# Reordering of the attention inner step on the tensor and vector engines: scores, cross-chunk products, masking and normalisation

A Trainium2 kernel in raw Bass, reviewed for correctness before it was run.

## The reference

~~~python
import numpy as np
import jax
import jax.numpy as jnp
def _softmax(x, axis=-1):
    return jax.nn.softmax(x, axis=axis)
def _gelu(x):
    return jax.nn.gelu(x, approximate=True)
def _silu(x):
    return jax.nn.silu(x)
def _sigmoid(x):
    return jax.nn.sigmoid(x)
def _layernorm(x, axis=-1, eps=1e-05):
    m = jnp.mean(x, axis=axis, keepdims=True)
    v = jnp.var(x, axis=axis, keepdims=True)
    return (x - m) / jnp.sqrt(v + eps)
def _scatter_add(tgt, idx, src, axis=0):
    return tgt.at[idx].add(src)
def _segment_sum(src, seg, n):
    return jax.ops.segment_sum(src, seg, n)
kernel_name = 'mk_seq_postln_d1_jaxref_r8_594410'
def setup_inputs(seed: int=0):
    np.random.seed(seed)
    _w = jnp.asarray
    def _L0_attn_setup():
        import jax, jax.numpy as jnp
        import numpy as np
        B, T, D = (1, 256, 128)
        H, DH, DV, DF = (16, 64, 64, 512)
        EPS_LN = 1e-05
        EPS_DEN = 1e-06
        def _layernorm(x, g, b):
            m = jnp.mean(x, axis=-1, keepdims=True)
            v = jnp.mean((x - m) ** 2, axis=-1, keepdims=True)
            return (x - m) / jnp.sqrt(v + EPS_LN) * g + b
        def _phi(x):
            return jax.nn.elu(x) + 1.0
        def _linear_attention(x, Wq, Wk, Wv, Wo):
            b, t, d = x.shape
            Q = _phi((x @ Wq).reshape(b, t, H, DH)).transpose(0, 2, 1, 3)
            K = _phi((x @ Wk).reshape(b, t, H, DH)).transpose(0, 2, 1, 3)
            V = (x @ Wv).reshape(b, t, H, DV).transpose(0, 2, 1, 3)
            KV = jnp.einsum('bhti,bhtj->bhtij', K, V)
            S = jnp.cumsum(KV, axis=2)
            z = jnp.cumsum(K, axis=2)
            num = jnp.einsum('bhti,bhtij->bhtj', Q, S)
            den = jnp.maximum(jnp.einsum('bhti,bhti->bht', Q, z), EPS_DEN)[..., None]
            out = (num / den).transpose(0, 2, 1, 3).reshape(b, t, H * DV)
            return out @ Wo
        key = jax.random.key(seed)
        ks = jax.random.split(key, 8)
        s = 0.02
        return {'x': jax.random.normal(ks[0], (B, T, D), dtype=jnp.float32), 'ln1_g': jnp.ones((D,), jnp.float32), 'ln1_b': jnp.zeros((D,), jnp.float32), 'Wq': jax.random.normal(ks[1], (D, H * DH), jnp.float32) * s, 'Wk': jax.random.normal(ks[2], (D, H * DH), jnp.float32) * s, 'Wv': jax.random.normal(ks[3], (D, H * DV), jnp.float32) * s, 'Wo': jax.random.normal(ks[4], (H * DV, D), jnp.float32) * s, 'ln2_g': jnp.ones((D,), jnp.float32), 'ln2_b': jnp.zeros((D,), jnp.float32), 'Wf1': jax.random.normal(ks[5], (D, DF), jnp.float32) * s, 'Wf2': jax.random.normal(ks[6], (DF, D), jnp.float32) * s}
    _L0_attn_in = _L0_attn_setup()
    def _L0_ffn_setup():
        import jax, jax.numpy as jnp
        import numpy as np
        B, S, H, F, E, K = (4, 256, 128, 512, 8, 2)
        key = jax.random.key(seed)
        ks = jax.random.split(key, 4)
        sc = lambda d: 1.0 / np.sqrt(d)
        return {'x': jax.random.normal(ks[0], (B, S, H), jnp.float32), 'gate_w': jax.random.normal(ks[1], (H, E), jnp.float32) * sc(H), 'gate_b': jnp.zeros((E,), jnp.float32), 'w1': jax.random.normal(ks[2], (E, H, F), jnp.float32) * sc(H), 'b1': jnp.zeros((E, F), jnp.float32), 'w2': jax.random.normal(ks[3], (E, F, H), jnp.float32) * sc(F), 'b2': jnp.zeros((E, H), jnp.float32)}
    _L0_ffn_in = _L0_ffn_setup()
    _d = {'L0_attn_x': _L0_attn_in['x'], 'L0_attn_ln1_g': _L0_attn_in['ln1_g'], 'L0_attn_ln1_b': _L0_attn_in['ln1_b'], 'L0_attn_Wq': _L0_attn_in['Wq'], 'L0_attn_Wk': _L0_attn_in['Wk'], 'L0_attn_Wv': _L0_attn_in['Wv'], 'L0_attn_Wo': _L0_attn_in['Wo'], 'L0_attn_ln2_g': _L0_attn_in['ln2_g'], 'L0_attn_ln2_b': _L0_attn_in['ln2_b'], 'L0_attn_Wf1': _L0_attn_in['Wf1'], 'L0_attn_Wf2': _L0_attn_in['Wf2'], 'L0_ffn_gate_w': _L0_ffn_in['gate_w'], 'L0_ffn_gate_b': _L0_ffn_in['gate_b'], 'L0_ffn_w1': _L0_ffn_in['w1'], 'L0_ffn_b1': _L0_ffn_in['b1'], 'L0_ffn_w2': _L0_ffn_in['w2'], 'L0_ffn_b2': _L0_ffn_in['b2']}
    _x0 = _d['L0_attn_x']
    _d['L0_attn_x'] = jax.random.normal(jax.random.fold_in(jax.random.key(seed), 1), (8, 512, 128), dtype=_x0.dtype)
    del _x0
    return _d
def reference(L0_attn_x, L0_attn_ln1_g, L0_attn_ln1_b, L0_attn_Wq, L0_attn_Wk, L0_attn_Wv, L0_attn_Wo, L0_attn_ln2_g, L0_attn_ln2_b, L0_attn_Wf1, L0_attn_Wf2, L0_ffn_gate_w, L0_ffn_gate_b, L0_ffn_w1, L0_ffn_b1, L0_ffn_w2, L0_ffn_b2):
    def _L0_attn_ref(x, ln1_g, ln1_b, Wq, Wk, Wv, Wo, ln2_g, ln2_b, Wf1, Wf2):
        import jax, jax.numpy as jnp
        import numpy as np
        B, T, D = (1, 256, 128)
        H, DH, DV, DF = (16, 64, 64, 512)
        EPS_LN = 1e-05
        EPS_DEN = 1e-06
        def _layernorm(x, g, b):
            m = jnp.mean(x, axis=-1, keepdims=True)
            v = jnp.mean((x - m) ** 2, axis=-1, keepdims=True)
            return (x - m) / jnp.sqrt(v + EPS_LN) * g + b
        def _phi(x):
            return jax.nn.elu(x) + 1.0
        def _linear_attention(x, Wq, Wk, Wv, Wo):
            b, t, d = x.shape
            Q = _phi((x @ Wq).reshape(b, t, H, DH)).transpose(0, 2, 1, 3)
            K = _phi((x @ Wk).reshape(b, t, H, DH)).transpose(0, 2, 1, 3)
            V = (x @ Wv).reshape(b, t, H, DV).transpose(0, 2, 1, 3)
            KV = jnp.einsum('bhti,bhtj->bhtij', K, V)
            S = jnp.cumsum(KV, axis=2)
            z = jnp.cumsum(K, axis=2)
            num = jnp.einsum('bhti,bhtij->bhtj', Q, S)
            den = jnp.maximum(jnp.einsum('bhti,bhti->bht', Q, z), EPS_DEN)[..., None]
            out = (num / den).transpose(0, 2, 1, 3).reshape(b, t, H * DV)
            return out @ Wo
        x = x + _linear_attention(_layernorm(x, ln1_g, ln1_b), Wq, Wk, Wv, Wo)
        h = _layernorm(x, ln2_g, ln2_b)
        x = x + jax.nn.gelu(h @ Wf1, approximate=False) @ Wf2
        return x
    def _L0_ffn_ref(x, gate_w, gate_b, w1, b1, w2, b2):
        import jax, jax.numpy as jnp
        import numpy as np
        B, S, H, F, E, K = (4, 256, 128, 512, 8, 2)
        Bb, Ss, Hh = x.shape
        xf = x.reshape(-1, Hh)
        gate = jax.nn.softmax(xf @ gate_w + gate_b)
        topv, topi = jax.lax.top_k(gate, K)
        topv = topv / topv.sum(-1, keepdims=True)
        combine = (jax.nn.one_hot(topi, gate.shape[-1], dtype=xf.dtype) * topv[..., None]).sum(1)
        def body(acc, p):
            w1e, b1e, w2e, b2e, ce = p
            h = jax.nn.relu(xf @ w1e + b1e)
            y = h @ w2e + b2e
            return (acc + y * ce[:, None], None)
        acc0 = jnp.zeros_like(xf)
        out, _ = jax.lax.scan(body, acc0, (w1, b1, w2, b2, combine.T))
        return out.reshape(Bb, Ss, Hh)
    x = L0_attn_x
    x = _layernorm(x + _L0_attn_ref(x, L0_attn_ln1_g, L0_attn_ln1_b, L0_attn_Wq, L0_attn_Wk, L0_attn_Wv, L0_attn_Wo, L0_attn_ln2_g, L0_attn_ln2_b, L0_attn_Wf1, L0_attn_Wf2), axis=-1)
    x = _layernorm(x + _L0_ffn_ref(x, L0_ffn_gate_w, L0_ffn_gate_b, L0_ffn_w1, L0_ffn_b1, L0_ffn_w2, L0_ffn_b2), axis=-1)
    return x
_drawn_inputs = setup_inputs
def setup_inputs(seed=0):
    import zlib
    import numpy as np
    out = dict(_drawn_inputs(seed))
    spreads = {'L0_attn_ln1_g': (1.0, 0.6),
     'L0_attn_ln1_b': (0.0, 0.317),
     'L0_attn_ln2_g': (1.0, 0.587),
     'L0_attn_ln2_b': (0.0, 0.351),
     'L0_ffn_gate_b': (0.0, 0.1),
     'L0_ffn_b1': (0.0, 0.1),
     'L0_ffn_b2': (0.0, 0.1)}
    factors = {'L0_attn_Wq': 66.408, 'L0_attn_Wk': 22.733}
    for name, (base, spread) in spreads.items():
        noise = np.random.default_rng([zlib.crc32(name.encode()), seed]).standard_normal(out[name].shape)
        drawn = base * np.exp(spread * noise) if base else spread * noise
        out[name] = jnp.asarray(drawn.astype(out[name].dtype))
    for name, factor in factors.items():
        out[name] = (out[name] * factor).astype(out[name].dtype)
    return out
~~~

## The kernel before

This version passed the check below.

Parts that the change does not touch are left out, as marked.

~~~python
from contextlib import ExitStack
import concourse.bass as bass
from concourse import mybir
F32 = mybir.dt.float32
F32R = mybir.dt.float32r
BF16 = mybir.dt.bfloat16
U32 = mybir.dt.uint32
I32 = mybir.dt.int32
ALU = mybir.AluOpType
ACT = mybir.ActivationFunctionType
AX = mybir.AxisListType
P = 128
B, T, D = 8, 512, 128
CH = T // P
H, DH = 16, 64
PAIRS = H // 2
DV1 = DH + 1
NF = 4
F = NF * P
E = 8
TOKENS = B * T
EPS_LN = 1e-5
EPS_DEN = 1e-6
WIDE = 2 * P
REGION = TOKENS + WIDE
PAIR_ROWS = 2 * TOKENS
ROW = 132
TILES = 39
RING = 8
YRING = 6
EARLY = 17
DUMMY = TILES - PAIR_ROWS // WIDE
PAD_DEST = PAIR_ROWS
DUMMY_DEST = PAD_DEST + E * WIDE
WORK = 19
RESULTS = DUMMY_DEST + E * WIDE
TWO_ROWS = 2 * T * (B - 2)
SETTLED = TWO_ROWS // WIDE + E - 1
UNITS = [(b, 0, CH) for b in range(B - 2)] + [(b, c, CH // 2) for b in (B - 2, B - 1) for c in (0, CH // 2)]
TURN = list(range(10))
BY_PE = list(range(2, 10))
READ = 8
def build(nc, x_d, ln1_g, ln1_b, wq_d, wk_d, wv_d, wo_d, ln2_g, ln2_b, wf1_d, wf2_d,
          gate_w, gate_b, w1_d, b1_d, w2_d, b2_d, out_d):
    rows_d = nc.dram_tensor("routed_rows", (E * REGION + DUMMY * WIDE, ROW), F32, kind="Internal").ap()
    res_d = nc.dram_tensor("expert_results", (RESULTS, D), F32, kind="Internal").ap()
    x3_d = nc.dram_tensor("moe_input", (TOKENS, D), F32, kind="Internal").ap()
    with ExitStack() as ctx:
        def sb(name, shape, dt=F32):
            return ctx.enter_context(nc.sbuf_tensor(name, shape, dt))
        def sem(name):
            return ctx.enter_context(nc.semaphore(name))
        wq = [sb(f"wq_{k}", [P, H * DH], F32R) for k in ("hi", "lo")]
        wk = [sb(f"wk_{k}", [P, H * DH], F32R) for k in ("hi", "lo")]
        wv = [sb(f"wv_{k}", [P, H * DH], F32R) for k in ("hi", "lo")]
        wo = [sb(f"wo_{k}", [P, PAIRS * D], F32R) for k in ("hi", "lo")]
        wf1 = [sb(f"wf1_{k}", [P, F], F32R) for k in ("hi", "lo")]
        wf2 = [sb(f"wf2_{k}", [P, F], F32R) for k in ("hi", "lo")]
# ... lines 59 to 76 left out
        PARTS = [(0, 0, P), (1, 0, P), (2, 0, 512), (0, P, 1024), (1, P, 1024), (2, 512, 1024)]
# ... lines 78 to 119 left out
        MS = TOKENS // WIDE
        gt32 = take(E * MS).rearrange("p (e m) -> p e m", e=E)
        REST = TILES - EARLY
        le = take(EARLY * E, ring_end).rearrange("p (t e) -> p t e", e=E)
        assert SETTLED + RING == TILES and spot[0] <= 11 * T
        le2 = take(REST * 2 * E, 12 * T).rearrange("p (t e) -> p t e", e=2 * E)
        assert spot[0] <= 13 * T
# ... lines 127 to 184 left out
        def ps(name, n):
            return ctx.enter_context(nc.psum_tensor(name, [P, n * 512], F32))
# ... lines 187 to 199 left out
        q_mm, k_mm, v_mm, sc_mm, kt_mm, u_mm, o_mm, ot_mm, wo_mm = (
            sem(n) for n in ("q_mm", "k_mm", "v_mm", "sc_mm", "kt_mm", "u_mm", "o_mm", "ot_mm", "wo_mm"))
        q_relu, q_exp, k_relu, k_exp, v_sb, kt_sb, ot_hi, yT_sb = (
            sem(n) for n in ("q_relu", "q_exp", "k_relu", "k_exp", "v_sb", "kt_sb", "ot_hi", "yT_sb"))
        q_phi, k_phi, a_msk, s_part, s_sb, o_den, o_sb, ot_lo = (
            sem(n) for n in ("q_phi", "k_phi", "a_msk", "s_part", "s_sb", "o_den", "o_sb", "ot_lo"))
# ... lines 206 to 227 left out
        CST_ALL = 14
        PLAN_ROWS = 13
        PLAN_EARLY = PLAN_ROWS + 4
        PLAN_CLASSES = PLAN_EARLY + 5
        PLAN_PADS = PLAN_CLASSES + 2
        PLAN_DONE = PLAN_PADS + 16
        HALF = NF // 2
        TP_STEPS = 4
        RK_STEPS = 5
# ... lines 237 to 252 left out
        def _(sp):
# ... lines 254 to 299 left out
            sp.wait_ge(sct, 16 * 2 * CH * (B - 2))
            sp.wait_ge(k_phi, PAIRS * B)
            for t in range(EARLY - 1):
                load_tile(t)
# ... lines 304 to 337 left out
        def _(pe):
            def split3(out, w, wcols, m, mcols, first=True, last=True):
                pe.matmul(out, w[0][:, wcols], m[0][:, mcols], start=first, stop=False)
                pe.matmul(out, w[1][:, wcols], m[0][:, mcols], start=False, stop=False)
                return pe.matmul(out, w[0][:, wcols], m[1][:, mcols], start=False, stop=last)
            def blk(c, n=P):
                return slice(c * n, (c + 1) * n)
            ALLT = slice(0, T)
            def turn(out, src):
                for c in range(CH):
                    mm = pe.transpose(out[:, blk(c)], src(c), ident[:, :])
                return mm
            def q_proj(par, p):
                split3(bkA[:, :], wq, blk(p), hT[par], ALLT).then_inc(q_mm, 1)
            def k_proj(par, p):
                split3(bkB[:, :], wk, blk(p), hT[par], ALLT).then_inc(k_mm, 1)
            def v_proj(par, half, c, bk=bkE):
                h, out = hT[par], bk[:, :]
                pe.matmul(out, h[0][:, blk(c)], wv[0][:, blk(half, 512)], start=True, stop=False)
                pe.matmul(out, h[1][:, blk(c)], wv[0][:, blk(half, 512)], start=False, stop=False)
                pe.matmul(out, h[0][:, blk(c)], wv[1][:, blk(half, 512)], start=False, stop=True).then_inc(v_mm, 1)
            def front_t(b):
                pe.wait_ge(ln_x[0], b + 1)
                turn(bkB, lambda c: xln[:, c, :]).then_inc(f1_mm, 1)
            def otr(g):
                pe.wait_ge(o_sb, g + 1)
                turn(bkF, lambda c: on[:, c, :]).then_inc(ot_mm, 1)
            def wo_acc(g):
                p = g % PAIRS
                pe.wait_ge(ot_lo, g + 1)
                if p == 0 and g > 0:
                    pe.wait_ge(yT_sb, g // PAIRS)
                split3(bkY[:, :], wo, blk(p), oT, ALLT, first=(p == 0), last=(p == PAIRS - 1)).then_inc(wo_mm, 1)
            def y_t(b, out):
                pe.wait_ge(yT_sb, b + 1)
                turn(out, lambda c: colT[:, blk(c)]).then_inc(yt_mm, 1)
            def h2_t(b, out):
                pe.wait_ge(ln_x[1], b + 1)
                turn(out, lambda c: x1[:, c, :]).then_inc(h2_mm, 1)
            def ffn1(b, f, out):
                if f == 0:
                    pe.wait_ge(h2_lo, b + 1)
                split3(out[:, :], wf1, blk(f), h2T, ALLT).then_inc(ff1_mm, 1)
            def ffn2(b, out):
                for f in range(NF):
                    pe.wait_ge(g_lo, b * NF + f + 1)
                    g = [gT[0][:, f, :], gT[1][:, f, :]]
                    mm = split3(out[:, :], wf2, blk(f), g, ALLT, first=(f == 0), last=(f == NF - 1))
                mm.then_inc(ff2_mm, 1)
            def y2_t(b, out):
                pe.wait_ge(y2_sb, b + 1)
                turn(out, lambda c: colT[:, blk(c)]).then_inc(y2_mm, 1)
            def x3_t(b, out):
                pe.wait_ge(ln_x[2], b + 1)
                turn(out, lambda c: routed[:, c, 0, 0:D]).then_inc(x3_mm, 1)
            def gate(b, out):
                pe.wait_ge(x3T_sb, b + 1)
                for c in range(CH):
                    mm = pe.matmul(out[:, blk(c, E)], colT[:, blk(c)], gw[:, :], start=True, stop=True)
                mm.then_inc(gate_mm, 1)
            def ranks(b, out):
                pe.wait_ge(tp, (b + 1) * TP_STEPS)
                flat = chosen[:, :, :].rearrange("p c e -> p (c e)")
                pe.matmul(out[:, 0:CH * E], before[:, :], flat, start=True, stop=False)
                for c in range(1, CH):
                    pe.matmul(out[:, c * E:CH * E], ones_b[:, :], flat[:, 0:(CH - c) * E], start=False,
                              stop=(c == CH - 1))
                for c in range(CH):
                    mm = pe.matmul(out[:, CH * E:(CH + 1) * E], ones_b[:, :], chosen[:, c, :], start=(c == 0),
                                   stop=(c == CH - 1))
                mm.then_inc(rank_mm, 1)
            HEADS = [slice(h * DH, (h + 1) * DH) for h in range(2)]
            def columns(g):
                b, p = g // PAIRS, g % PAIRS
                pe.wait_ge(kt_sb, g + 1)
                pe.wait_ge(v_sb, 2 * CH * b + (CH if p < PAIRS // 2 else 2 * CH))
                for c in range(CH - 1):
                    for h, hs in enumerate(HEADS):
                        mm = pe.matmul(bkC[hs, blk(c, DV1)], ktok[:, c, hs],
                                       va[:, c, 2 * p + h, :], start=True, stop=True)
                mm.then_inc(u_mm, 1)
                pe.wait_ge(a_msk, g + 1)
                for c in range(CH):
                    for h in range(2):
                        for rows in HEADS:
                            pe.matmul((bkG, bkH)[h][rows, blk(c, DV1)], am[h][:, c, rows],
                                      va[:, c, 2 * p + h, :], start=(c == 0), stop=False)
            def across(g):
                cur = g % 2
                pe.wait_ge(s_sb, g + 1)
                for c in range(1, CH):
                    if c == 2 and g + 1 < B * PAIRS:
                        pe.wait_ge(v_sb, min(CH + g + 1, 2 * CH * B))
                    for n, rows in enumerate(HEADS):
                        for h, hs in enumerate(HEADS):
                            mm = pe.matmul((bkG, bkH)[h][rows, blk(c, DV1)], qT[cur][hs, blk(2 * c + n, DH)],
                                           state[hs, c - 1, :], start=False, stop=(c == CH - 1))
                mm.then_inc(o_mm, 1)
            def scores(g):
                cur = g % 2
                for c in range(CH):
                    for n, rows in enumerate(HEADS):
                        for h, hs in enumerate(HEADS):
                            mm = pe.matmul((bkE, bkF)[h][rows, blk(c)], kT[cur][hs, blk(2 * c + n, DH)],
                                           qT[cur][hs, blk(c)], start=True, stop=True)
                mm.then_inc(sc_mm, 1)
            def keys_t(g):
                for c in range(CH - 1):
                    mm = pe.transpose(bkC[:, blk(c)], kT[g % 2][:, blk(c)], ident[:, :])
                mm.then_inc(kt_mm, 1)
            def a_free(g):
                pe.wait_ge(q_phi, min(g + 2, B * PAIRS))
            def b_free(g):
                pe.wait_ge(k_phi, min(g + 2, B * PAIRS))
            def step(b, p):
                g = b * PAIRS + p
                first, last = b == 0, b == B - 1
                nxt = g + 1 < B * PAIRS
                npar, np_ = (g + 1) // PAIRS % 2, (g + 1) % PAIRS
                if g > 0:
                    columns(g - 1)
                    if p == 2 and not first:
                        a_free(g - 1)
                        y_t(b - 1, bkA)
                    if p == 3 and not last:
                        b_free(g - 1)
                        front_t(b + 1)
                    across(g - 1)
                if g == 0:
                    pe.wait_ge(k_phi, 1)
                if g > 1:
                    pe.wait_ge(ot_lo, g - 1)
                if p == 4 and not first:
                    pe.wait_ge(gelu_sb, b * NF)
                scores(g)
                if p != 3:
                    keys_t(g)
                if not first:
                    if p == 3:
                        h2_t(b - 1, bkC)
                    if p == 5:
                        y2_t(b - 1, bkB)
                    if p == 6:
                        x3_t(b - 1, bkB)
                if p == 1 and g > 1:
                    wo_acc(g - 2)
                if nxt:
                    a_read = {2: [(x1_sb, b)], 5: [(y2_sb, b)], 7: [(lg_sb, b)]}.get(p, [])
                    if p == 0 and b > 1:
                        a_read = [(cnt_sb, b)]
                    for what, count in a_read:
                        if not first:
                            pe.wait_ge(what, count)
                    if g == 0:
                        pe.wait_ge(wlo, 5)
                    q_proj(npar, np_)
                if p in (5, 6):
                    wo_acc(g - 2)
                if nxt:
                    if p == 3 and not last:
                        pe.wait_ge(h32_sb, b + 2)
                    b_read = {5: [(s3_sb, b)], 6: [(x3T_sb, b)]}.get(p, [])
                    for what, count in b_read:
                        if not first:
                            pe.wait_ge(what, count)
                    k_proj(npar, np_)
                if g == 2:
                    pe.wait_ge(wof_lo, 1)
                if g > 1 and p not in (1, 5, 6):
                    wo_acc(g - 2)
                if p == 3:
                    if not first:
                        pe.wait_ge(h232_sb, b)
                    keys_t(g)
                pe.wait_ge(a_msk, g + 1)
                if g == 0:
                    pe.wait_ge(wlo, 6)
                if p < CH:
                    v_proj(b % 2, 1, p)
                elif not last:
                    pe.wait_ge(h_lo, b + 2)
                    v_proj(1 - b % 2, 0, p - CH)
                if g > 0:
                    otr(g - 1)
                if not first:
                    if p == 3:
                        a_free(g)
                        ffn1(b - 1, 0, bkA)
                        b_free(g)
                        ffn1(b - 1, 1, bkB)
                        pe.wait_ge(v_sb, CH + g + 1)
                        ffn1(b - 1, 2, bkE)
                        pe.wait_ge(ot_lo, g)
                        ffn1(b - 1, 3, bkF)
                    if p == 4:
                        a_free(g)
                        ffn2(b - 1, bkA)
                    if p == 6:
                        a_free(g)
                        gate(b - 1, bkA)
                    if p == 7 and not last:
                        a_free(g)
                        ranks(b - 1, bkA)
            pe.wait_ge(cst, 2)
            front_t(0)
            pe.wait_ge(cst, CST_ALL)
            pe.wait_ge(h_lo, 1)
            pe.wait_ge(wlo, 1)
            q_proj(0, 0)
            pe.wait_ge(wlo, 2)
            k_proj(0, 0)
            pe.wait_ge(wlo, 3)
            for c in range(CH):
                v_proj(0, 0, c, (bkC, bkE, bkF, bkG)[c])
            pe.wait_ge(v_sb, CH)
            for b in range(B):
                for p in range(PAIRS):
                    step(b, p)
            X, L, Y, R, S = bank[0], bank[2:4], bank[5:7], bank[1], bank[7]
            def expert(t):
                return pe.value_load(tile_e[0:1, t:t + 1], min_val=0, max_val=E - 1)
            def rows_t(t):
                n = t % RING
                if t >= 1:
                    pe.wait_ge(xt_lo, t)
                pe.wait_ge(ld_xg[n], 16 * (t // RING + 1))
# ... lines 564 to 566 left out
            def layer1(t):
# ... lines 568 to 571 left out
                for f in range(NF):
                    if t >= 1 and f % HALF == 0:
                        pe.wait_ge((ht_a, ht_v)[f // HALF], t)
                    out = L[f // 2][:, blk(f % 2, WIDE)]
# ... lines 576 to 609 left out
            pe.wait_ge(plan, PLAN_ROWS)
            g_last = B * PAIRS - 1
            columns(g_last)
            e = {0: expert(0)}
            ranks(B - 2, bkB)
            wo_acc(g_last - 1)
            across(g_last)
            rows_t(0)
            otr(g_last)
# ... lines 619 to 674 left out
        def _(act):
            def copy(out, src):
                return act.activation(out, src, ACT.Copy)
            def y_copy(b):
                act.wait_ge(wo_mm, PAIRS * (b + 1))
                copy(colT, bkY[:, :]).then_inc(yT_sb, 1)
            def front_scale(b, reuse):
# ... lines 682 to 729 left out
            def v_copy(n, half, c, bk=bkE):
                act.wait_ge(v_mm, n)
                copy(va[:, c, half * 8:(half + 1) * 8, 0:DH],
                     bk[:, :].rearrange("p (h j) -> p h j", h=8)).then_inc(v_sb, 1)
            def step(b, p):
                g = b * PAIRS + p
                first, last = b == 0, b == B - 1
                nxt = g + 1 < B * PAIRS
                if not first:
                    if p == 4:
# ... lines 740 to 745 left out
                    if p == 7:
                        gate_exp(b - 1)
                if p == 3 and not last:
                    front_scale(b + 1, True)
                    front_high(b + 1, 1 - b % 2)
                if p != 3:
                    ktok_copy(g)
                if p == 1 and not first:
                    y_copy(b - 1)
                if p == 3 and not first:
                    scale2(b - 1, bkC)
                if nxt:
                    q_exps(g + 1)
                if p == 3 and not first:
                    h2_copy(b - 1)
                if nxt:
# ... lines 762 to 770 left out
                if p == 3:
                    ktok_copy(g)
                if last and p >= CH:
                    act.wait_ge(plan, PLAN_ROWS)
                    for t in (2 * (p - CH), 2 * (p - CH) + 1):
# ... lines 776 to 783 left out
            act.dma_start(cols[:, 3:4], ln2_b.rearrange("(p o) -> p o", o=1)).then_inc(ld_gate, 16)
            act.dma_start(w_in[3].rearrange("p (t n) -> p t n", t=PAIRS),
                          wo_d.rearrange("(t p) n -> p t n", p=P)).then_inc(ld_wo, 16)
            act.dma_start(gw[:], gate_w).then_inc(ld_gate, 16)
# ... lines 788 to 809 left out
            for b in range(B):
                for p in range(PAIRS):
                    step(b, p)
            X, L, R, S = bank[0], bank[2:4], bank[1], bank[7]
# ... lines 814 to 825 left out
            def w1_stage(t):
                if t >= 2:
                    act.wait_ge(l1_mm, NF * (t - 1))
                copy(w1_now[t % 2][1][:, :], w1[1][:, bass.ds(e[t] * F, F)]).then_inc(w1_now_lo, 1)
                if READ <= t + 1 < TILES and t + 1 != EARLY:
                    e[t + 1] = expert(t + 1)
            def weigh(t):
# ... lines 833 to 855 left out
            rows_hi(0)
            ot_high(B * PAIRS - 1)
            rows_hi(1)
            act.wait_ge(ld_w2_b1, 32)
# ... lines 860 to 924 left out
        def _(dve):
# ... lines 926 to 987 left out
                                  gb[:, :].unsqueeze(1).broadcast_to([P, CH, E]), ALU.add
                                  ).then_inc(lg_sb, 1)
                dve.wait_ge(lg_sb, b + 1)
                dve.tensor_reduce(lmax[:, :], lg[:, :, :], AX.X, ALU.max).then_inc(lg_st, 1)
                dve.wait_ge(lg_st, 2 * b + 1)
                dve.tensor_tensor(lg[:, :, :], lg[:, :, :], lmax[:, :].unsqueeze(2).broadcast_to([P, CH, E]),
                                  ALU.subtract).then_inc(lg_st, 1)
            def top2(b):
                apart(dve)
                dve.wait_ge(ex_sb, b + 1)
                for c in range(CH):
                    ins = dve.max(top[:, c, :], pe_[:, c, :])
                ins.then_inc(tp, 1)
                apart(dve)
                dve.wait_ge(tp, TP_STEPS * b + 1)
                for c in range(CH):
                    ins = dve.max_index(topi[:, c, :], top[:, c, :], pe_[:, c, :])
                dve.tensor_tensor(wsum[:, :], top[:, :, 0], top[:, :, 1], ALU.add).then_inc(tp, 1)
                dve.wait_ge(tp, TP_STEPS * b + 2)
                dve.reciprocal(wsum[:, :], wsum[:, :])
                for k in range(2):
                    ins = dve.tensor_tensor(onehot[:, k, :, :],
                                            topi[:, :, k:k + 1].broadcast_to([P, CH, E]),
                                            iota_e[:, :].unsqueeze(1).broadcast_to([P, CH, E]), ALU.is_equal)
                ins.then_inc(tp, 1)
                dve.wait_ge(tp, TP_STEPS * b + 3)
                dve.tensor_tensor(routed[:, :, :, D + 1], top[:, :, 0:2],
                                  wsum[:, :].unsqueeze(2).broadcast_to([P, CH, 2]), ALU.mult)
                dve.tensor_tensor(chosen[:, :, :], onehot[:, 0, :, :], onehot[:, 1, :, :], ALU.add).then_inc(tp, 1)
            def place(b, src):
                dve.wait_ge(rank_mm, b + 1)
                dve.tensor_tensor(rank[:, :, :], src[:, 0:CH * E].rearrange("p (c e) -> p c e", c=CH),
                                  base[:, :].unsqueeze(1).broadcast_to([P, CH, E]), ALU.add).then_inc(rk, 1)
                dve.tensor_copy(routed[:, :, :, D].bitcast(U32), dest[:, :, :]).then_inc(rk, 1)
                dve.wait_ge(rk, RK_STEPS * b + 1)
                dve.tensor_tensor(base[:, :], src[:, CH * E:(CH + 1) * E], base[:, :], ALU.add).then_inc(cnt_sb, 1)
                dve.tensor_tensor(prod[:, :, :, :], onehot[:, :, :, :],
                                  rank[:, :, :].unsqueeze(1).broadcast_to([P, 2, CH, E]), ALU.mult).then_inc(rk, 1)
                dve.wait_ge(rk, RK_STEPS * b + 2)
                dve.tensor_scalar(dest[:, :, :], dest[:, :, :], float(2 * T), None, ALU.add).then_inc(rk, 1)
                dve.wait_ge(rk, RK_STEPS * b + 3)
                dve.tensor_reduce(slot_f[:, :, :], prod[:, :, :, :], AX.X, ALU.add).then_inc(rk, 1)
                dve.wait_ge(rk, RK_STEPS * b + 5)
                dve.tensor_copy(slot[:, :, :], slot_f[:, :, :]).then_inc(rt_sb, 1)
            def phi(out, pre, e):
                return dve.scalar_tensor_tensor(out=out, in0=pre[:, :], scalar=0.0, in1=e, op0=ALU.max, op1=ALU.add)
            def q_phis(g, gp):
                dve.wait_ge(q_exp, g + 1)
                phi(qT[gp], bkA, e_q).then_inc(q_phi, 1)
            def k_phis(g, gp):
                dve.wait_ge(k_exp, g + 1)
                phi(kT[gp], bkB, e_k).then_inc(k_phi, 1)
            def ot_low(g):
                dve.wait_ge(ot_hi, g + 1)
                low(oT[1][:, :], bkF[:, :], oT[0][:, :]).then_inc(ot_lo, 1)
            def mask(g):
                dve.wait_ge(sc_mm, g + 1)
                dve.tensor_tensor(am_all, sc_banks.rearrange("p (x s) -> p x s", s=P),
                                  causal[:, :].unsqueeze(1).broadcast_to([P, 2 * CH, P]), ALU.mult).then_inc(a_msk, 1)
            def normalise(g):
                dve.wait_ge(o_mm, g + 1)
                o4 = o_banks.rearrange("p (h x) -> p h x", h=2)[:, :, 0:CH * DV1].rearrange(
                    "p h (c j) -> p h c j", c=CH)
                den4 = den[:, :].rearrange("p (h c) -> p h c", h=2)
                dve.tensor_scalar(den4, o4[:, :, :, DH], EPS_DEN, None, ALU.max).then_inc(o_den, 1)
                dve.wait_ge(o_den, 2 * g + 1)
                dve.reciprocal(rden[:, :], den[:, :]).then_inc(o_den, 1)
                dve.wait_ge(o_den, 2 * g + 2)
                dve.tensor_tensor(on.rearrange("p c (h j) -> p h c j", h=2), o4[:, :, :, 0:DH],
                                  rden[:, :].rearrange("p (h c) -> p h c", h=2).unsqueeze(3).broadcast_to(
                                      [P, 2, CH, DH]), ALU.mult).then_inc(o_sb, 1)
            def states(g):
                dve.wait_ge(u_mm, g + 1)
                for c in range(CH - 1):
                    u = bkC[:, c * DV1:(c + 1) * DV1]
                    if c == 0:
                        ins = dve.tensor_copy(state[:, 0, :], u)
                    else:
                        ins = dve.tensor_tensor(state[:, c, :], u, state[:, c - 1, :], ALU.add)
                    if c < CH - 2:
                        ins.then_inc(s_part, 1)
                        dve.wait_ge(s_part, 2 * g + c + 1)
                ins.then_inc(s_sb, 1)
            def w1_low(e):
                dve.wait_ge(w1hi, e + 1)
                low(w1[1][:, e * F:(e + 1) * F], stage[:, e % 2, :], w1[0][:, e * F:(e + 1) * F]).then_inc(w1lo, 1)
            def step(b, p):
                g = b * PAIRS + p
                first, last = b == 0, b == B - 1
                nxt = g + 1 < B * PAIRS
                if g > 0:
                    states(g - 1)
                if g > 1 and p != 4:
                    ot_low(g - 2)
                if not first:
                    if p == 0 and b > 1:
                        place(b - 2, bkA)
                    if p == 2:
                        residual1(b - 1, bkA)
                    if p == 3:
                        norm2(b - 1)
                    if p == 4:
                        g_high(b - 1, (0, 1))
                    if p == 6:
                        norm3(b - 1)
                    if p == 7:
                        logits(b - 1, bkA)
                if g > 0:
                    normalise(g - 1)
                mask(g)
                if last:
                    if p == 0:
                        plan_full_tiles()
                    if p == 1:
                        plan_experts()
                    if p == 3:
                        plan_rows()
                    if p >= CH:
                        for t in (2 * (p - CH), 2 * (p - CH) + 1):
                            e[t] = expert(t)
                    if p == 6:
                        plan_bounds()
                if not first:
                    if p == 5:
                        residual2(b - 1, bkB)
                        stats2(b - 1)
                    if p == 7:
                        top2(b - 1)
                    if p == 2:
                        stats1(b - 1)
                    if p == 4:
                        g_high(b - 1, (2, 3))
                if p == 0 and first:
                    front_stats(1)
                if p == 4 and first:
                    w1_low(b)
                if p == 5 and first:
                    front_stats(2)
                if p == 1 and not last:
                    front_apply(b + 1)
                if nxt:
                    q_phis(g + 1, (g + 1) % 2)
                if p == 3 and not first:
                    low2(b - 1)
                if nxt:
                    k_phis(g + 1, (g + 1) % 2)
                if p == 3 and not last:
                    front_low(b + 1, 1 - b % 2)
                if p == 3:
                    ot_low(g - 1)
                if p == 4 and not first:
                    w1_low(b)
                    if b + 2 < B:
                        front_stats(b + 2)
            planned = [0]
            def then(ins):
                planned[0] += 1
                ins.then_inc(plan, 1)
                dve.wait_ge(plan, planned[0])
            def tiles_by_expert(rows, out):
                then(dve.tensor_tensor(gt32[:, :, :], rows[:, :].unsqueeze(2).broadcast_to([P, E, MS]),
                                       m32[:, :].unsqueeze(1).broadcast_to([P, E, MS]), ALU.is_gt))
                then(dve.tensor_reduce(out, gt32[:, :, :], AX.X, ALU.add))
            def experts_of(lt, n, upto, weight):
                eb = [P, n, upto.shape[-1]]
                then(dve.tensor_tensor(lt, upto.unsqueeze(1).broadcast_to(eb),
                                       tidx[:, 0:n].unsqueeze(2).broadcast_to(eb), ALU.is_le))
                then(dve.tensor_reduce(en[:, 0:n], lt, AX.X, ALU.add))
                then(dve.tensor_tensor(lt, lt, weight.unsqueeze(1).broadcast_to(eb), ALU.mult))
            def rows_of(lt, at, n):
                then(dve.tensor_reduce(cx[:, 0:n], lt, AX.X, ALU.add))
                then(dve.tensor_tensor(cx[:, 0:n], tidx[:, 0:n], cx[:, 0:n], ALU.subtract))
                if at > 0:
                    then(dve.tensor_scalar(cx[:, 0:n], cx[:, 0:n], start[:, 0:1], float(WIDE), ALU.add, ALU.mult))
                    then(dve.tensor_scalar(second[:, 0:n], en[:, 0:n], float(E), -float(E), ALU.is_ge, ALU.mult))
                    then(dve.tensor_tensor(en[:, 0:n], en[:, 0:n], second[:, 0:n], ALU.add))
                else:
                    then(dve.tensor_scalar(cx[:, 0:n], cx[:, 0:n], float(WIDE), None, ALU.mult))
                then(dve.scalar_tensor_tensor(out=tile_r[:, at:at + n], in0=en[:, 0:n], scalar=float(REGION),
                                              in1=cx[:, 0:n], op0=ALU.mult, op1=ALU.add))
                then(dve.tensor_scalar(tile_e[:, at:at + n], en[:, 0:n], float(E - 1), None, ALU.min))
            def plan_full_tiles():
                then(dve.scalar_tensor_tensor(out=cnt6[:, :], in0=iota_e[:, :], scalar=-float(REGION), in1=base[:, :],
                                              op0=ALU.mult, op1=ALU.add))
                then(dve.tensor_scalar(cnt[:, :], cnt6[:, :], -float(WIDE - 1), None, ALU.add))
                tiles_by_expert(cnt, nt[:, :])
                then(dve.tensor_tensor_scan(ntc[:, :], one_e[:, 0:E], nt[:, :], 0.0, ALU.mult, ALU.add))
            def plan_experts():
                experts_of(le, EARLY, ntc[:, :], nt[:, :])
            def plan_rows():
                rows_of(le, 0, EARLY)
                assert planned[0] == PLAN_ROWS
            def plan_bounds():
                then(dve.tensor_tensor(low_c[:, :], ntc[:, :], nt[:, :], ALU.subtract))
                then(dve.tensor_scalar(low_c[:, :], low_c[:, :], float(EARLY), None, ALU.min))
                then(dve.tensor_scalar(high_c[:, :], ntc[:, :], float(EARLY), None, ALU.min))
                then(dve.tensor_tensor(start[:, 0:E], high_c[:, :], low_c[:, :], ALU.subtract))
                assert planned[0] == PLAN_EARLY
            def plan_classes():
                tiles_by_expert(cnt6, start[:, E:2 * E])
# ... lines 1188 to 1213 left out
            def v_first(c, bk):
                dve.wait_ge(v_mm, c + 1)
                dve.tensor_copy(va[:, c, 0:8, 0:DH], bk[:, :].rearrange("p (h j) -> p h j", h=8)).then_inc(v_sb, 1)
            front_stats(0)
            front_apply(0)
# ... lines 1219 to 1231 left out
            for b in range(B):
                for p in range(PAIRS):
                    step(b, p)
            X, L, Y, R, S = bank[0], bank[2:4], bank[5:7], bank[1], bank[7]
# ... lines 1236 to 1239 left out
            def w1_stage(t):
                if t >= 2:
                    dve.wait_ge(l1_mm, NF * (t - 1))
                dve.tensor_copy(w1_now[t % 2][0][:, :], w1[0][:, bass.ds(e[t] * F, F)]).then_inc(w1_now_hi, 1)
                if READ <= t + 1 < TILES and t + 1 != EARLY:
                    e[t + 1] = expert(t + 1)
            def hidden_relu(t):
# ... lines 1247 to 1292 left out
            def unit_shift(u):
                n = UNITS[u][2]
                dve.wait_ge(c_r, TURN.index(u) + 1)
                dve.scalar_tensor_tensor(out=u_nmr[:, u, 0:n], in0=u_mv[:, u, 0:n, 0], scalar=-1.0, in1=u_rs[:, u, 0:n],
                                         op0=ALU.mult, op1=ALU.mult).then_inc(c_nm, 1)
            g_last = B * PAIRS - 1
            ot_low(g_last - 1)
            states(g_last)
            normalise(g_last)
# ... lines 1302 to 1304 left out
            rows_lo(0)
            ot_low(g_last)
            w1_stage(1)
            rows_lo(1)
# ... lines 1309 to 1397 left out
        def _(pool):
# ... lines 1399 to 1476 left out
            def sequence(b):
                def paced(c):
                    if b > 1:
                        pool.wait_ge(sc_mm, b * PAIRS + c + 1)
                        scatter_chunk(b - 2, c)
                paced(0)
# ... lines 1483 to 1540 left out
_INS = ["L0_attn_x", "L0_attn_ln1_g", "L0_attn_ln1_b", "L0_attn_Wq", "L0_attn_Wk", "L0_attn_Wv", "L0_attn_Wo",
        "L0_attn_ln2_g", "L0_attn_ln2_b", "L0_attn_Wf1", "L0_attn_Wf2", "L0_ffn_gate_w", "L0_ffn_gate_b",
        "L0_ffn_w1", "L0_ffn_b1", "L0_ffn_w2", "L0_ffn_b2"]
def kernel(**inputs):
# ... lines 1545 to 1549 left out
    for name in _INS:
        a = np.ascontiguousarray(inputs[name])
        arrays[f"in_{name}"] = a
        args.append(nc.dram_tensor(f"in_{name}", a.shape, mybir.dt.from_np(a.dtype), kind="ExternalInput").ap())
    args.append(nc.dram_tensor("out", (B, T, D), F32, kind="ExternalOutput").ap())
# ... lines 1555 to 1558 left out
~~~

## The change

The change overlaps the tensor and vector engines better in each head-pair step. The tensor engine issues `scores(g)` before `across(g - 1)`, so it has work while the vector engine forms the running states. The vector engine applies the causal mask to the new scores before it normalises the previous pair, and drains the transposed output before building the states. The wait that protects the score bank from the value copy moves out of `across` and stands in front of `scores`.

~~~diff
--- before.py
+++ after.py
@@ -425,10 +425,8 @@
             def across(g):
                 cur = g % 2
                 pe.wait_ge(s_sb, g + 1)
                 for c in range(1, CH):
-                    if c == 2 and g + 1 < B * PAIRS:
-                        pe.wait_ge(v_sb, min(CH + g + 1, 2 * CH * B))
                     for n, rows in enumerate(HEADS):
                         for h, hs in enumerate(HEADS):
                             mm = pe.matmul((bkG, bkH)[h][rows, blk(c, DV1)], qT[cur][hs, blk(2 * c + n, DH)],
                                            state[hs, c - 1, :], start=False, stop=(c == CH - 1))
@@ -461,16 +459,19 @@
                         y_t(b - 1, bkA)
                     if p == 3 and not last:
                         b_free(g - 1)
                         front_t(b + 1)
-                    across(g - 1)
                 if g == 0:
                     pe.wait_ge(k_phi, 1)
+                if g > 0:
+                    pe.wait_ge(v_sb, CH + g)
                 if g > 1:
                     pe.wait_ge(ot_lo, g - 1)
                 if p == 4 and not first:
                     pe.wait_ge(gelu_sb, b * NF)
                 scores(g)
+                if g > 0:
+                    across(g - 1)
                 if p != 3:
                     keys_t(g)
                 if not first:
                     if p == 3:
@@ -1074,12 +1075,12 @@
             def step(b, p):
                 g = b * PAIRS + p
                 first, last = b == 0, b == B - 1
                 nxt = g + 1 < B * PAIRS
+                if g > 1 and p != 4:
+                    ot_low(g - 2)
                 if g > 0:
                     states(g - 1)
-                if g > 1 and p != 4:
-                    ot_low(g - 2)
                 if not first:
                     if p == 0 and b > 1:
                         place(b - 2, bkA)
                     if p == 2:
@@ -1091,11 +1092,11 @@
                     if p == 6:
                         norm3(b - 1)
                     if p == 7:
                         logits(b - 1, bkA)
+                mask(g)
                 if g > 0:
                     normalise(g - 1)
-                mask(g)
                 if last:
                     if p == 0:
                         plan_full_tiles()
                     if p == 1:
~~~

## The check

The check is the build for the chip, then a run in the instruction-level simulator with its race detector on. The run must end, and the outputs must be finite and agree with the reference within bounds. The ways it can end:

A. it passes
B. a data race: two accesses to the same memory (SBUF, PSUM or DRAM) that nothing orders, a PSUM bank conflict among them
C. a semaphore race: a wait that different increments can meet, or an increment or clear that is not ordered with a wait and can change what the wait sees
D. deadlock or hang: instructions wait on each other for ever, whether the build finds the cycle, the simulator stops, or the run times out
E. NaN or inf turns up in an output or on the way
F. wrong values: finite, but they differ from the reference by more than the check allows
G. a read of memory that was never written or still holds another tile's data, or an access out of bounds
H. the build refuses the kernel: no space, an operand or instruction that the hardware rules do not allow, or a check of the builder such as low-precision accumulation
I. the chip stops the program with an error

## The review, before the run

**Score banks bkE and bkF.** `scores(g)` overwrites bkE, where the previous step's `v_proj` result was read by `v_copy`, and bkF, where `otr(g - 2)` was read by `ot_low(g - 2)`.
- The bkF guard `pe.wait_ge(ot_lo, g - 1)` is unchanged. At p == 4 the needed `ot_low` ran at the end of vector step p == 3.
- The bkE guard is now `pe.wait_ge(v_sb, CH + g)`, under `if g > 0`. It has to hold for every g from 1 to 63, so its count needs checking.

**Counting `v_sb`.** Each increment follows one `v_proj`, since `v_first` and `v_copy` both wait on `v_mm`.
- The prologue issues CH = 4.
- In the steps, `if p < CH` gives 4 per batch over 8 batches, which is 32.
- `elif not last` gives 4 per batch over 7 batches, which is 28.
- The total is 4 + 32 + 28 = 64 = 2 * CH * B. The largest wait in `columns` agrees: 2 * 4 * 7 + 8 = 64.

Now the new wait in the last batch:
- g = 60 (b = 7, p = 4) asks for 64, which is reached by the copy of step 59.
- g = 61 (p = 5) asks for 65, g = 62 for 66 and g = 63 for 67.

Steps 60 to 63 issue no `v_proj`, so `v_sb` stops at 64. The removed line had the cap `min(CH + g + 1, 2 * CH * B)`, so `across(60)` waited for 64. The new line drops the cap. `a_free` and `b_free` keep theirs for the same reason.

**What follows at g = 61.** The tensor queue stops in front of `scores(61)`.
- The vector engine finishes `states(60)` and then stands in `mask(61)` on `sc_mm` >= 62.
- The scalar engine needs later tensor results such as `kt_mm`.
- No other visible code increments `v_sb`. Extra copies in the omitted lines would have no `v_mm` to wait for.

**Output banks bkG and bkH.** `mask(g)` now precedes `normalise(g - 1)`, so `a_msk` >= g + 1 no longer implies that the old outputs were read. `columns(g)` still cannot overwrite them early. `otr(g - 1)`, at the end of tensor step g, waits on `o_sb` >= g, and `columns(g)` comes in step g + 1. Safe.

**bkC.** `states(g - 1)` reads it and `keys_t(g)` or `h2_t` rewrites it. `across(g - 1)`, with its `s_sb` >= g wait, still comes before both. Safe.

**`am`.** `mask(g)` overwrites what `columns(g - 1)` read. It waits on `sc_mm` >= g + 1 from `scores(g)`, which is issued after `columns(g - 1)`. The Trainium skill's TensorE page says matmuls complete in program order. Safe.

**`qT`, `state`, `on`.**
- `q_phis(g + 1)` overwrites the parity that `across(g - 1)` reads, and still follows `normalise(g - 1)` with its `o_mm` wait.
- `states(g - 1)` waits for `u_mm` from columns issued after `across(g - 2)`.
- `on` is rewritten only after an `o_mm` that follows `otr(g - 2)`.

All safe.

**Accumulation.** `scores(g)` now falls between the opening matmuls in `columns` and the closing ones in `across`, but in other banks. By the Trainium skill's PSUM page, `first_mm` clears bits only in its own bank and quadrants, so the open groups in bkG and bkH survive.

**Bank overlap.** `mask(g)` reads bkE and bkF while `across(g - 1)` writes bkG and bkH. The banks are distinct.

**Cycles from the new order.** `ot_low(g - 2)` needs only `otr(g - 2)` and the scalar copy, both from earlier work. `mask(g)` needs `scores(g)`, which needs no `normalise(g - 1)`. The `gelu_sb` wait at p == 4 depends on the previous step's `ffn1`. No cycle was found there.

**Tail.** `across(g_last)` never took the removed wait, and the vector tail already ran `ot_low` before `states`.

Shapes, dtypes and arithmetic are unchanged. The place that deserves the least trust is `pe.wait_ge(v_sb, CH + g)` in the last three steps.

Chances: A 2%, B 2%, C 1%, D 93%, E 0%, F 1%, G 0.5%, H 0.5%, I 0%.

Forecast: D

## The result

The version failed with a data race.

~~~text
RaceCondition: Single-core race (core 0)
READ(work) without proper synchronization with prior op WRITE(work) which is DVE instruction #39, but this READ is only synchronized with DVE instructions through #30.
Prior Instruction I-11904 : DVE TensorScalarPtr wait:S[q_exp]>=2 out=[dt.float32@work_set+512:[[9728, 128], [1, 512]]] in=[dt.float32@bank_q_set:[[512, 128], [1, 512]], 0, dt.float32@work_set+4096:[[9728, 128], [1, 512]]] op0=AluOpType.max reverse0=False op1=AluOpType.add reverse1=False apply_transpose=False is_tensor_scalar_addr=False is_scalar_tensor_tensor=True is_tensor_tensor_scan=False negate_second_output=False  update:S[q_phi]++1
Current Instruction I-948 :  PE Matmult wait:S[v_sb]>=5 out=[dt.float32@banks_sc_set:[[1024, 64], [1, 128]]] in=[dt.float32@work_set+512:[[9728, 64], [1, 128]], dt.float32@work_set+1536:[[9728, 64], [1, 64]]] start_tensor_calc=True stop_tensor_calc=True tile_size=(64, 64) tile_position=(0, 0) 
~~~

## The repair

A later version passed the same check. Against the failing version:

~~~diff
--- before.py
+++ after.py
@@ -454,22 +454,21 @@
                 npar, np_ = (g + 1) // PAIRS % 2, (g + 1) % PAIRS
                 if g > 0:
                     columns(g - 1)
                     if p == 2 and not first:
                         a_free(g - 1)
                         y_t(b - 1, bkA)
                     if p == 3 and not last:
                         b_free(g - 1)
                         front_t(b + 1)
-                if g == 0:
-                    pe.wait_ge(k_phi, 1)
+                pe.wait_ge(k_phi, g + 1)
                 if g > 0:
-                    pe.wait_ge(v_sb, CH + g)
+                    pe.wait_ge(v_sb, min(CH + g, 2 * CH * B))
                 if g > 1:
                     pe.wait_ge(ot_lo, g - 1)
                 if p == 4 and not first:
                     pe.wait_ge(gelu_sb, b * NF)
                 scores(g)
                 if g > 0:
                     across(g - 1)
                 if p != 3:
                     keys_t(g)
~~~

## Why

**The lines.** The fault comes from moving `across(g - 1)` below `scores(g)` in the tensor engine's `step`. `scores(g)` reads `kT[cur]` and `qT[cur]`. Those are written by `q_phis(g)` and `k_phis(g)`, which for g >= 1 the vector engine runs in its step g - 1 as `q_phis(g + 1, (g + 1) % 2)` and `k_phis(g + 1, (g + 1) % 2)`.

**What ordered them before.** `scores(g)` had no wait of its own on `q_phi` or `k_phi`, except `if g == 0: pe.wait_ge(k_phi, 1)`. On some trips `a_free(g - 1)` at p == 2 or `b_free(g - 1)` at p == 3, placed for `y_t` and `front_t`, also waits on one of the two. The order came through `across(g - 1)`, which began with `pe.wait_ge(s_sb, g)` in effect. The g-th `s_sb` increment comes from `states(g - 1)` in vector step g. On the in-order vector queue that is after both phi writes of step g - 1. The wait thus covered the scores' inputs without naming them.

**What is left at g = 1.** After the change the tensor engine passes these waits between `k_proj(npar, np_)` of step 0 and `scores(1)`:
- `a_msk` >= 1 and `wlo` >= 6, and from `columns(0)` also `kt_sb` >= 1 and `v_sb` >= 4;
- the new `pe.wait_ge(v_sb, CH + g)`, which is `v_sb` >= 5.

The `kt_sb` and later `v_sb` increments come from the scalar engine. The `wlo` increments stand in lines left out; the message shows that none of these waits orders the read past vector instruction #30. `a_msk` >= 1 comes from `mask(0)`, which precedes `q_phis(1)` in vector step 0. The `ot_lo` wait is under `if g > 1`, so it does not apply.

**The message.** The read carries `wait:S[v_sb]>=5`. Since 4 + g = 5, it is `scores(1)`. The write carries `wait:S[q_exp]>=2`, which `q_phis` asks for at g = 1, and updates `q_phi`. Both touch `work_set+512`, so that is `qT[1]`. The write is vector instruction #39, while the read is ordered only through #30. The same matmul reads `work_set+1536`, the `kT[1]` operand, which is equally uncovered.

**How far it reaches.** By reading, only g = 1 is exposed. For g >= 2, `pe.wait_ge(ot_lo, g - 1)` needs `ot_low(g - 2)`. That runs at the head of vector step g or, for p == 4, at the end of step g - 1. Both places follow `k_phis(g)`.

**The repair.** `pe.wait_ge(k_phi, g + 1)` removes the race. `k_phis(g)` follows `q_phis(g)` on the vector queue, so one count covers both operands. The largest count is 64, the total `PAIRS * B` that other lines also wait for. This is a real ordering and does not merely silence the check.

`pe.wait_ge(v_sb, min(CH + g, 2 * CH * B))` has nothing to do with the message. It restores the cap. By count `v_sb` ends at 64, while the uncapped wait asks for 65 to 67 at g = 61 to 63, so the failing version also held a hang further on.

**Not settled.** The run reports the race and shows no hang. The two repair lines were not run apart. That the `k_phi` line alone would leave the hang is counted, not run. Which instruction is #30 cannot be counted from the printed code, though `mask(0)` fits.

## On a chip

Yes, it could do harm: `scores(1)` may read `qT[1]` or `kT[1]` before or while the vector engine writes them, and the first batch's second head pair would get wrong scores. The Trainium skill's architecture overview says that the engines run in parallel and that only semaphores order them; whether the timing would hit the window is not shown. By the count in the code, the uncapped `v_sb` wait would also never be met on a chip.

## The review in hindsight

The review chose D. Its count of `v_sb` (64 increments against a wait for 65) was sound, and the repair restores that cap, but this defect lies at g = 61. The race at g = 1 was reported first, and the review gave B 2%.

The gap shows in the entry on `qT`, which is right in what it says: "`q_phis(g + 1)` overwrites the parity that `across(g - 1)` reads, and still follows `normalise(g - 1)` with its `o_mm` wait." It checked only that the buffer is not overwritten too early. It never asked what makes `qT[cur]` and `kT[cur]` ready for `scores(g)`, the call that had been moved earlier. For `scores(g)` it checked the banks written, bkE and bkF, and not the operands read.

The printed code shows the gap. At g = 1 no phi wait stands in front of `scores`: `pe.wait_ge(k_phi, 1)` is under `if g == 0`, and `a_free(g - 1)` and `b_free(g - 1)` come only at p == 2 and p == 3. The `s_sb` wait that covered later trips moved behind `scores` with `across`. At g = 1 even the `ot_lo` wait is absent. Having found one convincing fault late in the loop, the review did not rank it against faults on the first trips.

## What to carry to other kernels

When a call moves ahead of another on one engine, list the waits inside the call it now precedes, and ask which of the moved call's inputs those waits covered through the other engine's program order. Check reads of fresh data as well as reuse of old buffers. Walk the first trips separately, since guards such as `if g > 1` can leave exactly one trip uncovered. A fault counted out late in a loop does not settle how the kernel fails first.
